# A change to a kernel

A Trainium2 kernel in Tile for eight cores. Each change is traced through the code before it is run; then its result is given, and at the end why.

## The inputs

From the reference program:

~~~python
kernel_name = 'mk_adaln_d1_jaxref_r4_a8c630'
_drawn_inputs = setup_float32
def setup_float32(seed: int=0):
    np.random.seed(seed)
    _w = jnp.asarray
    def _L0_attn_setup():
        import jax, jax.numpy as jnp
        import numpy as np
        B, S, DIM = (2, 512, 256)
        H, DH = (16, 64)
        WIN = 128
        key = jax.random.key(0)
        k1, k2, k3 = jax.random.split(key, 3)
        x = jax.random.normal(k1, (B, S, DIM), dtype=jnp.float32)
        Wqkv = jax.random.normal(k2, (DIM, 3 * H * DH), dtype=jnp.float32) * DIM ** (-0.5)
        Wout = jax.random.normal(k3, (H * DH, DIM), dtype=jnp.float32) * (H * DH) ** (-0.5)
        return {'x': x, 'Wqkv': Wqkv, 'Wout': Wout}
    _L0_attn_in = _L0_attn_setup()
    def _L0_ffn_setup():
        import math
        import jax, jax.numpy as jnp
        import numpy as np
        B, L, D, FF, E, K = (4, 512, 256, 1024, 8, 2)
        CAPACITY_FACTOR = 1.25
        T = B * L
        CAP = math.ceil(CAPACITY_FACTOR * T * K / E)
        key = jax.random.key(0)
        ks = jax.random.split(key, 7)
        return {'h': jax.random.normal(ks[0], (B, L, D), dtype=jnp.float32), 'gate_w': 0.02 * jax.random.normal(ks[1], (E, D), dtype=jnp.float32), 'gate_b': jnp.zeros((E,), dtype=jnp.float32), 'W1': 0.02 * jax.random.normal(ks[2], (E, D, FF), dtype=jnp.float32), 'b1': jnp.zeros((E, FF), dtype=jnp.float32), 'W2': 0.02 * jax.random.normal(ks[3], (E, FF, D), dtype=jnp.float32), 'b2': jnp.zeros((E, D), dtype=jnp.float32)}
    _L0_ffn_in = _L0_ffn_setup()
    _L0_c = _w((lambda *s: np.random.randn(*s).astype(np.float32) * 0.05)(2, 256))
    _L0_wmod = _w((lambda *s: np.random.randn(*s).astype(np.float32) * 0.05)(256, 6 * 256) * 256 ** (-0.5))
    _d = {'L0_attn_x': _L0_attn_in['x'], 'L0_attn_Wqkv': _L0_attn_in['Wqkv'], 'L0_attn_Wout': _L0_attn_in['Wout'], 'L0_ffn_gate_w': _L0_ffn_in['gate_w'], 'L0_ffn_gate_b': _L0_ffn_in['gate_b'], 'L0_ffn_W1': _L0_ffn_in['W1'], 'L0_ffn_b1': _L0_ffn_in['b1'], 'L0_ffn_W2': _L0_ffn_in['W2'], 'L0_ffn_b2': _L0_ffn_in['b2'], 'L0_c': _L0_c, 'L0_wmod': _L0_wmod}
    _x0 = _d['L0_attn_x']
    _d['L0_attn_x'] = jax.random.normal(jax.random.fold_in(jax.random.key(0), 1), (2, 2048, 256), dtype=_x0.dtype)
    del _x0
    return _d
def setup_float32(seed=0):
    import zlib
    import numpy as np
    out = dict(_drawn_inputs(seed))
    spreads = {'L0_ffn_gate_b': (0.0, 0.8), 'L0_ffn_b1': (0.0, 0.8), 'L0_ffn_b2': (0.0, 0.8)}
    factors = {'L0_ffn_gate_w': 5.811, 'L0_ffn_W1': 7.522, 'L0_ffn_W2': 6.024}
    for name, (base, spread) in spreads.items():
        noise = np.random.default_rng([zlib.crc32(name.encode()), seed]).standard_normal(out[name].shape)
        drawn = base * np.exp(spread * noise) if base else spread * noise
        out[name] = jnp.asarray(drawn.astype(out[name].dtype))
    for name, factor in factors.items():
        out[name] = (out[name] * factor).astype(out[name].dtype)
    return out
def setup_inputs():
    return {k: jnp.asarray(v).astype(jnp.bfloat16) for k, v in setup_float32(0).items()}
~~~

## The kernel

This version passes the check below.

~~~python
import concourse.bass as bass
import concourse.tile as tile
from concourse import mybir
BF = mybir.dt.bfloat16
HF = mybir.dt.float16
F32 = mybir.dt.float32
U32 = mybir.dt.uint32
I32 = mybir.dt.int32
ACTF = mybir.ActivationFunctionType
ALU = mybir.AluOpType
AX = mybir.AxisListType
ENG = mybir.EngineType
CAP = 640.0
def input_shard_spec():
    return {
        "L0_attn_x": ("core_a", None, None),
        "L0_c": ("core_a", None),
    }
def kernel(tc, ins, outs):
    nc = tc.nc
    x = ins["L0_attn_x"]
    Wqkv, Wout = ins["L0_attn_Wqkv"], ins["L0_attn_Wout"]
    gate_w, gate_b = ins["L0_ffn_gate_w"], ins["L0_ffn_gate_b"]
    W1, b1, W2, b2 = ins["L0_ffn_W1"], ins["L0_ffn_b1"], ins["L0_ffn_W2"], ins["L0_ffn_b2"]
    c, wmod = ins["L0_c"], ins["L0_wmod"]
    out = outs[0]
    pid_s = nc.sync.partition_id()
    pid_v = nc.vector.partition_id()
    q_s = pid_s % 4
    with tc.sbuf_pool(name="const", bufs=1) as cp, tc.sbuf_pool(name="work", bufs=2) as wp, \
            tc.psum_pool(name="ps", bufs=1) as pp:
        bufs = {"s": 4, "a": 3, "acc": 1}
        def psum(tag, shape, dt, name):
            return pp.tile(shape, dt, name=name, tag=tag, bufs=bufs[tag])
        nc.scalar.preload_act_table_set("natural_log_exp_and_others")
        x_sb = cp.tile([128, 5, 256], BF, name="x_sb")
        hs = ((q_s * 4 + 15) % 16) * 128
        nc.sync.dma_start(out=x_sb[:, 0, :], in_=x[0, bass.ds(hs, 128), :])
        nc.sync.dma_start(out=x_sb[:, 1:5, :], in_=x[0, bass.ds(q_s * 512, 512), :].rearrange("(n p) d -> p n d", p=128))
        cT = cp.tile([128, 2], BF, name="cT")
        nc.scalar.dma_start(out=cT[:], in_=c[0, :].rearrange("(k p) -> p k", p=128))
        wmod_sb = cp.tile([128, 2, 1536], BF, name="wmod_sb")
        wmod_r = wmod[:, :].rearrange("(k p) e -> p k e", p=128)
        nc.sync.dma_start(out=wmod_sb[:, :, 0:512], in_=wmod_r[:, :, 0:512])
        wqkv_sb = cp.tile([128, 2, 3072], BF, name="wqkv_sb")
        for j in (2, 1, 0):
            nc.sync.dma_start(out=wqkv_sb[:, :, j * 1024:(j + 1) * 1024],
                              in_=Wqkv[:, j * 1024:(j + 1) * 1024].rearrange("(k p) e -> p k e", p=128))
        nc.sync.dma_start(out=wmod_sb[:, :, 512:1536], in_=wmod_r[:, :, 512:1536])
        wout_sb = cp.tile([128, 8, 256], BF, name="wout_sb")
        nc.sync.dma_start(out=wout_sb[:], in_=Wout[:, :].rearrange("(k p) e -> p k e", p=128))
        gw8 = cp.tile([8, 256], BF, name="gw8")
        nc.sync.dma_start(out=gw8[:], in_=gate_w[:, :])
        gbias = cp.tile([128, 8], BF, name="gbias")
        nc.sync.dma_start(out=gbias[:], in_=gate_b[:].rearrange("(o e) -> o e", o=1).to_broadcast([128, 8]))
        b1n = cp.tile([128, 128], BF, name="b1n")
        nc.gpsimd.memset(b1n[64:128, :], 0.0)
        nc.sync.dma_start(out=b1n[0:64, :], in_=b1[:, :].rearrange("e (f p) -> (e f) p", p=128))
        b2n = cp.tile([8, 256], BF, name="b2n")
        nc.sync.dma_start(out=b2n[:], in_=b2[:, :])
        w1_sb = cp.tile([128, 8, 2, 1024], BF, name="w1_sb")
        w2_sb = cp.tile([128, 8, 8, 256], BF, name="w2_sb")
        for e in range(8):
            nc.sync.dma_start(out=w1_sb[:, e], in_=W1[e].rearrange("(k p) f -> p k f", p=128))
            nc.sync.dma_start(out=w2_sb[:, e], in_=W2[e].rearrange("(k p) d -> p k d", p=128))
        ones_f = cp.tile([128, 128], F32, name="ones_f")
        nc.gpsimd.memset(ones_f[:], 1.0)
        ident = cp.tile([128, 128], F32, name="ident")
        nc.gpsimd.affine_select(out=ident[:], in_=ones_f[:], compare_op=ALU.is_equal, fill=0.0, base=0,
                                pattern=[[-1, 128]], channel_multiplier=1)
        ident_h = cp.tile([128, 128], HF, name="ident_h")
        nc.vector.tensor_copy(ident_h[:], ident[:])
        ident_b = cp.tile([128, 128], BF, name="ident_b")
        nc.vector.tensor_copy(ident_b[:], ident[:])
        ones_b = cp.tile([128, 128], BF, name="ones_b")
        nc.vector.memset(ones_b[:], 1.0)
        tri_b = cp.tile([128, 128], BF, name="tri_b")
        nc.gpsimd.affine_select(out=tri_b[:], in_=ones_b[:], compare_op=ALU.is_ge, fill=0.0, base=0,
                                pattern=[[1, 128]], channel_multiplier=-1)
        iota8 = cp.tile([128, 8], F32, name="iota8")
        nc.gpsimd.iota(iota8[:], pattern=[[1, 8]], base=0, channel_multiplier=0, allow_small_or_imprecise_dtypes=True)
        iotaS = cp.tile([128, 512], HF, name="iotaS")
        nc.gpsimd.iota(iotaS[:], pattern=[[1, 512]], base=1, channel_multiplier=0, allow_small_or_imprecise_dtypes=True)
        iota1 = cp.tile([128, 256], HF, name="iota1")
        nc.gpsimd.iota(iota1[:], pattern=[[1, 256]], base=1, channel_multiplier=0, allow_small_or_imprecise_dtypes=True)
        ptab = cp.tile([128, 8], F32, name="ptab")
        nc.vector.memset(ptab[:], 1.0)
        nc.vector.memset(ptab[:, 0:1], 0.0)
        nc.vector.memset(ptab[:, 4:5], 0.0)
        flag = cp.tile([128, 1], F32, name="flag")
        nc.vector.tensor_copy(flag[:], ptab[:, bass.ds(pid_v, 1)])
        lt_i = cp.tile([128, 8, 8], F32, name="lt_i")
        nc.vector.memset(lt_i[:], 0.0)
        for j in range(1, 8):
            nc.vector.memset(lt_i[:, j, 0:j], 1.0)
        ltm = cp.tile([128, 8], F32, name="ltm")
        nc.vector.tensor_copy(ltm[:], lt_i[:].rearrange("p j r -> p (j r)")[:, bass.ds(pid_v * 8, 8)])
        eps_t = cp.tile([128, 1], F32, name="eps_t")
        nc.vector.memset(eps_t[:], 1e-5)
        wz = cp.tile([128, 512], BF, name="wz")
        nc.vector.memset(wz[:], 0.0)
        wps_ = psum("s", [128, 512], F32, "warm")
        for i in range(13):
            nc.tensor.matmul(wps_[:], lhsT=wz[:, 0:128], rhs=wz[:], start=True, stop=True)
        ce = cp.tile([128, 2], F32, name="ce")
        nc.scalar.activation(out=ce[:], in_=cT[:], func=ACTF.Exp, scale=-1.0)
        nc.vector.tensor_scalar(out=ce[:], in0=ce[:], scalar1=1.0, scalar2=None, op0=ALU.add)
        nc.vector.reciprocal(out=ce[:], in_=ce[:])
        sc = cp.tile([128, 2], F32, name="sc")
        nc.vector.tensor_tensor(out=sc[:], in0=cT[:], in1=ce[:], op=ALU.mult)
        scB = cp.tile([128, 2, 128], BF, name="scB")
        nc.vector.tensor_copy(scB[:], sc[:].unsqueeze(2).to_broadcast([128, 2, 128]))
        modT = cp.tile([128, 6, 2], F32, name="modT")
        def mod_cols(m0, m1):
            modp = psum("a", [128, 512], F32, "modp")
            for m in range(m0, m1):
                for k in range(2):
                    nc.tensor.matmul(modp[:, m:m + 1], lhsT=wmod_sb[:, k, m * 128:(m + 1) * 128], rhs=scB[:, k, 0:1],
                                     start=(k == 0), stop=(k == 1))
            nc.vector.tensor_copy(modT[:].rearrange("p a b -> p (a b)")[:, m0:m1], modp[:, m0:m1])
        mod_cols(0, 4)
        sa, sb = modT[:, 0, :], modT[:, 3, :]
        ca1 = cp.tile([128, 2], F32, name="ca1")
        cb1 = cp.tile([128, 2], F32, name="cb1")
        nc.vector.tensor_scalar(out=ca1[:], in0=modT[:, 1, :], scalar1=1.0, scalar2=None, op0=ALU.add)
        def gate(out_, in_, shape, name):
            sg = wp.tile(shape, F32, name="sg" + name, bufs=1)
            nc.vector.tensor_scalar(out=sg[:], in0=in_, scalar1=0.0, scalar2=None, op0=ALU.is_ge)
            nc.vector.tensor_scalar(out=sg[:], in0=sg[:], scalar1=2.0, scalar2=-1.0, op0=ALU.mult, op1=ALU.add)
            ab = wp.tile(shape, F32, name="ab" + name, bufs=1)
            nc.vector.tensor_tensor(out=ab[:], in0=in_, in1=sg[:], op=ALU.mult)
            nc.vector.tensor_scalar(out=ab[:], in0=ab[:], scalar1=0.25, scalar2=None, op0=ALU.max)
            nc.vector.tensor_tensor(out=out_, in0=ab[:], in1=sg[:], op=ALU.mult)
        def rows_gate(gi, name):
            gp = psum("a", [128, 512], F32, "gp")
            for k in range(2):
                nc.tensor.matmul(gp[:, 0:256], lhsT=scB[:, k, :], rhs=wmod_sb[:, k, gi * 256:(gi + 1) * 256],
                                 start=(k == 0), stop=(k == 1))
            g = cp.tile([128, 256], F32, name=name)
            gate(g[:], gp[:, 0:256], [128, 256], "r")
            return g
        def rstd(var_ap, n, tag):
            rs = wp.tile([128, n], F32, name="rs", tag=tag)
            nc.scalar.activation(out=rs[:], in_=var_ap, func=ACTF.Ln, bias=eps_t[:, 0:1])
            nc.scalar.activation(out=rs[:], in_=rs[:], func=ACTF.Exp, scale=-0.5)
            return rs
        st1 = cp.tile([128, 5, 6], F32, name="st1")
        mv1 = cp.tile([128, 5, 2], F32, name="mv1")
        h_n = cp.tile([128, 5, 256], HF, name="h_n")
        hT = cp.tile([128, 2, 640], HF, name="hT")
        def ln1(i0, i1):
            for i in range(i0, i1):
                nc.vector.bn_stats(out=st1[:, i, :], in_=x_sb[:, i, :])
            for i in range(i0, i1):
                nc.vector.bn_aggr(out=mv1[:, i, :], in_=st1[:, i, :])
            rs1 = rstd(mv1[:, i0:i1, 1], i1 - i0, "rs1%d" % i0)
            for i in range(i0, i1):
                nc.vector.tensor_scalar(out=h_n[:, i, :], in0=x_sb[:, i, :], scalar1=mv1[:, i, 0:1], scalar2=rs1[:, i - i0:i - i0 + 1],
                                        op0=ALU.subtract, op1=ALU.mult)
        def ln1_tr(i0, i1):
            for k in range(2):
                tp = psum("a", [128, 512], HF, "tp")
                for i in range(i0, i1):
                    nc.tensor.transpose(tp[:, (i - i0) * 128:(i - i0 + 1) * 128], h_n[:, i, k * 128:(k + 1) * 128], ident_h[:])
                dst, src = hT[:, k, i0 * 128:i1 * 128], tp[:, 0:(i1 - i0) * 128]
                if k == 0:
                    nc.scalar.activation(out=dst, in_=src, func=ACTF.Identity, scale=ca1[:, k:k + 1], bias=sa[:, k:k + 1])
                else:
                    nc.vector.tensor_scalar(out=dst, in0=src, scalar1=ca1[:, k:k + 1], scalar2=sa[:, k:k + 1],
                                            op0=ALU.mult, op1=ALU.add)
        ln1(0, 3)
        ln1_tr(0, 3)
        qT = cp.tile([128, 8, 512], HF, name="qT", tag="kq")
        kT = cp.tile([128, 8, 640], HF, name="kT")
        v_sb = cp.tile([128, 5, 16, 65], HF, name="v_sb")
        nc.gpsimd.memset(v_sb[:, :, :, 64:65], 1.0)
        nc.gpsimd.tensor_scalar(out=v_sb[:, 0, :, 64:65], in0=v_sb[:, 0, :, 64:65], scalar1=flag[:, 0:1], scalar2=None,
                                op0=ALU.mult)
        def v_half(j, hf):
            ps = psum("a", [128, 512], F32, "vps")
            for k in range(2):
                nc.tensor.matmul(ps[:], lhsT=hT[:, k, j * 128:(j + 1) * 128],
                                 rhs=wqkv_sb[:, k, 2048 + hf * 512:2048 + (hf + 1) * 512], start=(k == 0), stop=(k == 1))
            dst = v_sb[:, j, hf * 8:hf * 8 + 8, 0:64]
            src = ps[:].rearrange("p (h d) -> p h d", d=64)
            if j == 0:
                nc.vector.tensor_scalar(out=dst, in0=src, scalar1=flag[:, 0:1], scalar2=None, op0=ALU.mult)
            elif hf == 0:
                nc.vector.tensor_copy(dst, src)
            else:
                nc.scalar.copy(out=dst, in_=src)
        def qk_pair(hf, p):
            q0 = 256 * hf
            ps = psum("a", [128, 512], F32, "qps")
            for k in range(2):
                nc.tensor.matmul(ps[:, 0:256], lhsT=wqkv_sb[:, k, p * 128:(p + 1) * 128], rhs=hT[:, k, 128 + q0:384 + q0],
                                 start=(k == 0), stop=(k == 1))
            nc.scalar.copy(out=qT[:, p, q0:q0 + 256], in_=ps[:, 0:256])
            k0, k1 = (0, 384) if hf == 0 else (384, 640)
            ps = psum("a", [128, 512], F32, "kps")
            for k in range(2):
                nc.tensor.matmul(ps[:, 0:k1 - k0], lhsT=wqkv_sb[:, k, 1024 + p * 128:1024 + (p + 1) * 128], rhs=hT[:, k, k0:k1],
                                 start=(k == 0), stop=(k == 1))
            nc.vector.tensor_copy(kT[:, p, k0:k1], ps[:, 0:k1 - k0])
        rec_all = cp.tile([128, 2, 8, 2, 2], F32, name="rec_all")
        def attn_scores(hf, p):
            pss = [psum("s", [128, 512], F32, "sps%d" % h) for h in range(2)]
            for (j, i0, i1, s0) in ((0, 0, 1, 0), (1, 0, 2, 1), (2, 1, 2, 3)):
                for h in range(2):
                    r = slice(h * 64, h * 64 + 64)
                    nc.tensor.matmul(pss[h][:, s0 * 128:(s0 + i1 - i0) * 128],
                                     lhsT=kT[r, p, (2 * hf + j) * 128:(2 * hf + j + 1) * 128],
                                     rhs=qT[r, p, (2 * hf + i0) * 128:(2 * hf + i1) * 128], start=True, stop=True)
            pt = wp.tile([128, 2, 2, 2, 128], HF, name="pt", bufs=4)
            for h in range(2):
                nc.scalar.activation(out=pt[:, h].rearrange("p b c d -> p (b c d)"), in_=pss[h][:], func=ACTF.Exp, scale=0.125)
            for b in range(2):
                sgn = 1 if b == 0 else -1
                nc.gpsimd.affine_select(out=pt[:, :, :, b, :], in_=pt[:, :, :, b, :], compare_op=ALU.is_ge, fill=0.0,
                                        base=(-1 if b == 0 else 0), pattern=[[0, 2], [0, 2], [-sgn, 128]],
                                        channel_multiplier=sgn)
            return pt
        def attn_av(hf, p, pt):
            ops = psum("a", [128, 2, 2, 65], F32, "ops")
            for i in range(2):
                for h in range(2):
                    for b in range(2):
                        nc.tensor.matmul(ops[:, i, h, :], lhsT=pt[:, h, i, b, :],
                                         rhs=v_sb[:, 2 * hf + i + b, 2 * p + h, :], start=(b == 0), stop=(b == 1))
            rec = rec_all[:, hf, p].unsqueeze(3)
            nc.vector.reciprocal(out=rec, in_=ops[:, :, :, 64:65])
            o = wp.tile([128, 2, 128], HF, name="o", bufs=4)
            nc.vector.tensor_tensor(out=o[:].rearrange("q i (h d) -> q i h d", d=64),
                                    in0=ops[:, :, :, 0:64], in1=rec.to_broadcast([128, 2, 2, 64]), op=ALU.mult)
            return o
        def attn_tr(hf, p, o):
            tp = psum("a", [128, 256], HF, "otp")
            for i in range(2):
                nc.tensor.transpose(tp[:, i * 128:(i + 1) * 128], o[:, i, :], ident_h[:])
            oT = wp.tile([128, 256], HF, name="oT", bufs=4)
            if p % 2 == 0:
                nc.scalar.copy(out=oT[:], in_=tp[:])
            else:
                nc.vector.tensor_copy(oT[:], tp[:])
            return oT
        def attn_proj(p, oT, acc):
            for i in range(2):
                nc.tensor.matmul(acc[:, i, :], lhsT=oT[:, i * 128:(i + 1) * 128], rhs=woutg[:, p, :],
                                 start=(p == 0 and i == 0), stop=(p == 7 and i == 1), skip_group_check=True)
        gwm = cp.tile([128, 2, 8], F32, name="gwm")
        cstB = cp.tile([128, 8], F32, name="cstB")
        b1f = cp.tile([128, 8, 8], F32, name="b1f")
        b2g = cp.tile([8, 256], BF, name="b2g")
        woutg = cp.tile([128, 8, 256], HF, name="woutg")
        cbR = cp.tile([128, 256], F32, name="cbR")
        sbR = cp.tile([128, 256], F32, name="sbR")
        def prep_rows():
            gp = psum("a", [128, 512], F32, "gp")
            for j, gi in enumerate((4, 3)):
                for k in range(2):
                    nc.tensor.matmul(gp[:, j * 256:j * 256 + 256], lhsT=scB[:, k, :], rhs=wmod_sb[:, k, gi * 256:(gi + 1) * 256],
                                     start=(k == 0), stop=(k == 1))
            nc.vector.tensor_scalar(out=cbR[:], in0=gp[:, 0:256], scalar1=1.0, scalar2=None, op0=ALU.add)
            nc.vector.tensor_copy(sbR[:], gp[:, 256:512])
            gb = rows_gate(5, "gb_b")
            nc.vector.tensor_tensor(out=b2g[:], in0=b2n[:], in1=gb[0:8, :], op=ALU.mult)
            return gb
        def prep_gate():
            ps = psum("a", [128, 512], BF, "gwp")
            gwTf = wp.tile([128, 2, 8], F32, name="gwTf", bufs=1)
            sbB = wp.tile([128, 2, 128], F32, name="sbB", bufs=1)
            for k in range(2):
                nc.tensor.transpose(ps[:, k * 8:(k + 1) * 8], gw8[:, k * 128:(k + 1) * 128], ident_b[0:8, 0:8])
            nc.vector.tensor_copy(gwTf[:].rearrange("p a b -> p (a b)"), ps[:, 0:16])
            for k in range(2):
                nc.vector.tensor_scalar(out=gwm[:, k, :], in0=gwTf[:, k, :], scalar1=cb1[:, k:k + 1], scalar2=None, op0=ALU.mult)
            nc.vector.tensor_copy(sbB[:], sb.unsqueeze(2).to_broadcast([128, 2, 128]))
            ps2 = psum("a", [128, 512], F32, "cstp")
            for k in range(2):
                nc.tensor.matmul(ps2[:, 0:8], lhsT=sbB[:, k, :], rhs=gwTf[:, k, :], start=(k == 0), stop=(k == 1))
            nc.vector.tensor_tensor(out=cstB[:], in0=ps2[:, 0:8], in1=gbias[:], op=ALU.add)
            ps3 = psum("a", [128, 512], BF, "bp")
            nc.tensor.transpose(ps3[:, 0:128], b1n[:], ident_b[:])
            nc.vector.tensor_copy(b1f[:].rearrange("p a b -> p (a b)"), ps3[:, 0:64])
        x1 = cp.tile([128, 4, 256], F32, name="x1")
        h2n = cp.tile([128, 4, 256], F32, name="h2n")
        h2b = cp.tile([128, 4, 256], BF, name="h2b")
        lg = cp.tile([128, 4, 8], F32, name="lg")
        def post(hf, acc):
            bl = slice(2 * hf, 2 * hf + 2)
            nc.vector.tensor_tensor(out=x1[:, bl, :], in0=acc[:], in1=x_sb[:, 1 + 2 * hf:3 + 2 * hf, :], op=ALU.add)
            yield
            st = wp.tile([128, 2, 6], F32, name="st")
            mv = wp.tile([128, 2, 2], F32, name="mv")
            for i in range(2):
                nc.vector.bn_stats(out=st[:, i, :], in_=x1[:, 2 * hf + i, :])
                yield
            for i in range(2):
                nc.vector.bn_aggr(out=mv[:, i, :], in_=st[:, i, :])
            yield
            rs2 = wp.tile([128, 2], F32, name="rs2")
            nc.scalar.activation(out=rs2[:], in_=mv[:, :, 1], func=ACTF.Ln, bias=eps_t[:, 0:1])
            yield
            nc.scalar.activation(out=rs2[:], in_=rs2[:], func=ACTF.Exp, scale=-0.5)
            yield
            yield
            for i in range(2):
                nc.vector.tensor_scalar(out=h2n[:, 2 * hf + i, :], in0=x1[:, 2 * hf + i, :], scalar1=mv[:, i, 0:1],
                                        scalar2=rs2[:, i:i + 1], op0=ALU.subtract, op1=ALU.mult)
                yield
            hm_ = wp.tile([128, 2, 256], F32, name="hmod", bufs=1)
            nc.gpsimd.tensor_tensor(out=hm_[:], in0=h2n[:, bl, :], in1=cbR[:].unsqueeze(1).to_broadcast([128, 2, 256]), op=ALU.mult)
            nc.gpsimd.tensor_tensor(out=h2b[:, bl, :], in0=hm_[:], in1=sbR[:].unsqueeze(1).to_broadcast([128, 2, 256]), op=ALU.add)
            yield
            tq = psum("a", [128, 512], F32, "tq")
            for i in range(2):
                for k in range(2):
                    nc.tensor.transpose(tq[:, (2 * i + k) * 128:(2 * i + k + 1) * 128], h2n[:, 2 * hf + i, k * 128:(k + 1) * 128], ident[:])
            yield
            h2T = wp.tile([128, 512], F32, name="h2T", bufs=1)
            nc.scalar.copy(out=h2T[:], in_=tq[:])
            yield
            yield
            yield
            lp = psum("a", [128, 512], F32, "lp")
            for i in range(2):
                for k in range(2):
                    nc.tensor.matmul(lp[:, i * 8:i * 8 + 8], lhsT=h2T[:, (2 * i + k) * 128:(2 * i + k + 1) * 128], rhs=gwm[:, k, :],
                                     start=(k == 0), stop=(k == 1))
            yield
            yield
            nc.vector.tensor_tensor(out=lg[:, bl, :], in0=lp[:, 0:16].rearrange("p (i e) -> p i e", i=2),
                                    in1=cstB[:].unsqueeze(1).to_broadcast([128, 2, 8]), op=ALU.add)
            yield
        m8 = cp.tile([128, 4, 8], F32, name="m8")
        ix = cp.tile([128, 4, 8], U32, name="ix")
        oh = cp.tile([128, 4, 3, 8], BF, name="oh")
        slot = cp.tile([128, 4, 2], F32, name="slot")
        prb = cp.tile([128, 4, 2], F32, name="prb")
        cc_ = [cp.tile([128, 3, 24], F32, name="cc%d" % h) for h in range(2)]
        nb = [cp.tile([128, 2, 8], I32, name="nb%d" % h) for h in range(2)]
        zero8 = cp.tile([128, 8], F32, name="zero8")
        nc.vector.memset(zero8[:], 0.0)
        def routing(hf):
            bl = slice(2 * hf, 2 * hf + 2)
            for i in range(2 * hf, 2 * hf + 2):
                nc.vector.max(out=m8[:, i, :], in_=lg[:, i, :])
            yield
            for i in range(2 * hf, 2 * hf + 2):
                nc.vector.max_index(out=ix[:, i, :], in_max=m8[:, i, :], in_values=lg[:, i, :])
            yield
            nc.vector.tensor_tensor(out=oh[:, bl, 0:2, :], in0=ix[:, bl, 0:2].unsqueeze(3).to_broadcast([128, 2, 2, 8]),
                                    in1=iota8[:].unsqueeze(1).unsqueeze(1).to_broadcast([128, 2, 2, 8]), op=ALU.is_equal)
            yield
            nc.vector.tensor_tensor(out=oh[:, bl, 2, :], in0=oh[:, bl, 0, :], in1=oh[:, bl, 1, :], op=ALU.add)
            yield
            yield
            ps = psum("a", [128, 512], F32, "cps")
            f = lambda i: oh[:, 2 * hf + i].rearrange("p c e -> p (c e)")
            nc.tensor.matmul(ps[:, 48:72], lhsT=ones_b[:], rhs=f(0), start=True, stop=False)
            nc.tensor.matmul(ps[:, 48:72], lhsT=ones_b[:], rhs=f(1), start=False, stop=True)
            nc.tensor.matmul(ps[:, 0:24], lhsT=tri_b[:], rhs=f(0), start=True, stop=True)
            nc.tensor.matmul(ps[:, 24:48], lhsT=ones_b[:], rhs=f(0), start=True, stop=False)
            nc.tensor.matmul(ps[:, 24:48], lhsT=tri_b[:], rhs=f(1), start=False, stop=True)
            yield
            yield
            cc = cc_[hf]
            nc.vector.tensor_copy(cc[:].rearrange("p i f -> p (i f)"), ps[:, 0:72])
            yield
            n_e = cc[:, 2, 16:24]
            nc.vector.tensor_scalar(out=nb[hf][:, 0, :], in0=n_e, scalar1=1.0, scalar2=None, op0=ALU.max)
            inc = wp.tile([128, 8], F32, name="inc")
            nc.vector.tensor_tensor_scan(out=inc[:], data0=n_e, data1=zero8[:], initial=0.0, op0=ALU.add, op1=ALU.add)
            yield
            nc.vector.tensor_tensor(out=nb[hf][:, 1, :], in0=inc[:], in1=n_e, op=ALU.subtract)
            nc.vector.tensor_tensor(out=inc[:], in0=inc[:], in1=n_e, op=ALU.subtract)
            yield
            sl = wp.tile([128, 2, 8], F32, name="sl")
            nc.vector.tensor_tensor(out=sl[:], in0=cc[:, 0:2, 16:24], in1=inc[:].unsqueeze(1).to_broadcast([128, 2, 8]), op=ALU.add)
            yield
            sl2 = wp.tile([128, 2, 2, 8], F32, name="sl2")
            nc.vector.tensor_tensor(out=sl2[:], in0=sl[:].unsqueeze(2).to_broadcast([128, 2, 2, 8]), in1=oh[:, bl, 0:2, :], op=ALU.mult)
            yield
            nc.vector.tensor_reduce(out=slot[:, bl, :], in_=sl2[:], op=ALU.add, axis=AX.X)
            yield
        def probs():
            ex = wp.tile([128, 4, 8], F32, name="ex", bufs=1)
            nc.vector.tensor_tensor(out=ex[:], in0=m8[:], in1=m8[:, :, 0:1].to_broadcast([128, 4, 8]), op=ALU.subtract)
            yield
            nc.scalar.activation(out=ex[:], in_=ex[:], func=ACTF.Exp)
            yield
            yield
            se = wp.tile([128, 4, 1], F32, name="se", bufs=1)
            nc.vector.tensor_reduce(out=se[:], in_=ex[:], op=ALU.add, axis=AX.X)
            yield
            nc.vector.reciprocal(out=se[:], in_=se[:])
            yield
            nc.vector.tensor_tensor(out=prb[:], in0=ex[:, :, 0:2], in1=se[:].to_broadcast([128, 4, 2]), op=ALU.mult)
            yield
        ybT = [cp.tile([128, 2, 768], BF, name="ybT%d" % h) for h in range(2)]
        ytiles = []
        engs = {"pe": (nc.tensor, ENG.PE), "act": (nc.scalar, ENG.Activation), "dve": (nc.vector, ENG.DVE)}
        one_i = cp.tile([1, 2], I32, name="one_i")
        nc.vector.memset(one_i[:], 1)
        nc.vector.memset(one_i[:, 1:2], 256)
        why = "constants, or counts and bases of 256 tokens"
        consts = {key: nc.values_load_multi_w_load_instructions(one_i[0:1, :], engines=[et], min_val=1, max_val=256,
                                                                skip_runtime_bounds_check_because=why)[1]
                  for key, (_, et) in engs.items()}
        def y_psum(tag):
            y = psum(tag, [128, 2, 256], F32, "y_" + tag)
            nc.tensor.matmul(y[:].rearrange("p a b -> p (a b)"), lhsT=wz[:, 0:128], rhs=wz[:], start=True, stop=True)
            ytiles.append(y)
        chain = []
        def fill():
            while chain:
                try:
                    next(chain[0])
                    return
                except StopIteration:
                    chain.pop(0)
        class Experts:
            def __init__(self, hf):
                self.hf = hf
                self.shp = {}
                self.ohe, self.xg, self.hm = {}, {}, {}
            def load(self):
                hf = self.hf
                self.posr = wp.tile([128, 2, 8], F32, name="posr")
                nc.vector.tensor_tensor(out=self.posr[:], in0=cc_[hf][:, 0:2, 16:24], in1=oh[:, 2 * hf:2 * hf + 2, 2, :], op=ALU.mult)
                ld = lambda r, et, lo, hi: nc.values_load_multi_w_load_instructions(
                    nb[hf][0:1, r, :], engines=[et], min_val=lo, max_val=hi, skip_runtime_bounds_check_because=why)[1]
                self.ns = {key: ld(0, engs[key][1], 1, 256) for key in ("dve", "pe", "act")}
                self.base = ld(1, ENG.Activation, 0, 512)
            def pick(self, e):
                for key in ("dve", "pe", "act"):
                    eng = engs[key][0]
                    one, step = consts[key]
                    n = self.ns[key][e]
                    r = (e % 4) * 2
                    self.shp[key, e] = eng.shape_register(r)
                    if key == "act":
                        eng.move_shape([self.shp[key, e]], [[(one, n)]])
                    elif key == "pe":
                        self.shp["pe0", e] = eng.shape_register(r + 1)
                        eng.move_shape([self.shp[key, e], self.shp["pe0", e]], [[(one, n)], [(0, n)]])
                    else:
                        self.shp["dve2", e] = eng.shape_register(r + 1)
                        eng.move_shape([self.shp[key, e], self.shp["dve2", e]], [[(one, n)], [(step, 2), (one, n)]])
                sdve = self.shp["dve", e]
                self.ohe[e] = []
                for i in range(2):
                    o = wp.tile([128, 256], BF, name="ohe%d" % i, bufs=3)
                    nc.vector.tensor_scalar(out=o[:].shape_from_register(sdve), in0=iota1[:].shape_from_register(sdve),
                                            scalar1=self.posr[:, i, e:e + 1], scalar2=None, op0=ALU.is_equal)
                    self.ohe[e].append(o)
            def gather(self, e):
                hf, spe = self.hf, self.shp["pe", e]
                ps = psum("a", [128, 2, 256], F32, "xps")
                ohe = self.ohe.pop(e)
                for k in range(2):
                    for i in range(2):
                        nc.tensor.matmul(ps[:, k, :].shape_from_register(spe), lhsT=h2b[:, 2 * hf + i, k * 128:(k + 1) * 128],
                                         rhs=ohe[i][:].shape_from_register(spe), start=(i == 0), stop=(i == 1))
                xg = wp.tile([128, 2, 256], BF, name="xg", bufs=3)
                s2 = self.shp["dve2", e]
                nc.vector.tensor_copy(xg[:].shape_from_register(s2), ps[:].shape_from_register(s2))
                self.xg[e] = xg
            def mm1(self, e, f0):
                spe, sact, sdve2 = self.shp["pe", e], self.shp["act", e], self.shp["dve2", e]
                xg = self.xg[e]
                hm = self.hm.setdefault(e, [])
                for f in (f0, f0 + 2):
                    o = psum("s", [128, 2, 256], F32, "hps")
                    on_act = f == f0
                    for j in range(2):
                        for k in range(2):
                            nc.tensor.matmul(o[:, j, :].shape_from_register(spe), lhsT=w1_sb[:, e, k, (f + j) * 128:(f + j + 1) * 128],
                                             rhs=xg[:, k, :].shape_from_register(spe), start=(k == 0), stop=(k == 1 and on_act))
                        if not on_act:
                            c0 = e * 8 + f + j
                            nc.tensor.matmul(o[:, j, :].shape_from_register(spe), lhsT=b1n[:],
                                             rhs=ident_b[:, c0:c0 + 1].to_broadcast([128, 256]).shape_from_register(self.shp["pe0", e]),
                                             start=False, stop=True)
                    m = wp.tile([128, 2, 256], BF, name="hm%d" % f, bufs=2)
                    if on_act:
                        for j in range(2):
                            nc.scalar.activation(out=m[:, j, :].shape_from_register(sact), in_=o[:, j, :].shape_from_register(sact),
                                                 func=ACTF.Relu, bias=b1f[:, e, f + j:f + j + 1])
                            fill()
                    else:
                        nc.vector.tensor_scalar(out=m[:].shape_from_register(sdve2), in0=o[:].shape_from_register(sdve2),
                                                scalar1=0.0, scalar2=None, op0=ALU.max)
                        fill()
                        fill()
                    hm += [m[:, 0, :], m[:, 1, :]]
            def mm2(self, e, k):
                spe, hm = self.shp["pe", e], self.hm[e]
                for f in range(8):
                    nc.tensor.matmul(ytiles[e % 2][:, k, :].shape_from_register(spe), lhsT=w2_sb[:, e, f, k * 128:(k + 1) * 128],
                                     rhs=hm[f].shape_from_register(spe), start=(f == 0), stop=(f == 7))
            def store(self, e):
                nc.scalar.copy(out=ybT[self.hf][:, :, bass.ds(self.base[e], 256)], in_=ytiles[e % 2][:])
            def step(self, e):
                if e + 2 < 8:
                    self.pick(e + 2)
                if e + 1 < 8:
                    self.gather(e + 1)
                if e < 8:
                    self.mm1(e, 0)
                if 0 <= e - 2:
                    self.store(e - 2)
                if 0 <= e - 1 < 8:
                    self.mm2(e - 1, 0)
                if e < 8:
                    self.mm1(e, 4)
                if 0 <= e - 1 < 8:
                    self.mm2(e - 1, 1)
            def finish(self):
                self.step(8)
                self.store(7)
        every = cp.tile([128, 8, 16], F32, name="every")
        cw = cp.tile([128, 4, 2], F32, name="cw")
        def exchange_counts():
            cnt2 = cp.tile([128, 16], F32, name="cnt2")
            nc.vector.tensor_tensor(out=cnt2[:], in0=cc_[0][:, 2, 0:16], in1=cc_[1][:, 2, 0:16], op=ALU.add)
            with tc.collective(replica_groups=[list(range(8))], shared_outs=[every[:]], sems=1) as cc:
                (recv,) = cc.sems
                inc = cc.remote_dma_broadcast_einops(every[:], cnt2[:], remote_sem=recv, repeat="R p f -> S p R f")
                cc.wait_inc(recv, inc, acquire=[every[:]])
            yield
        wsum = cp.tile([128, 4, 8], BF, name="wsum")
        def keep_weights():
            base = cp.tile([128, 16], F32, name="base")
            ev2 = cp.tile([128, 16, 8], F32, name="ev2")
            nc.vector.tensor_tensor(out=ev2[:], in0=every[:].rearrange("p r f -> p f r"),
                                    in1=ltm[:].unsqueeze(1).to_broadcast([128, 16, 8]), op=ALU.mult)
            yield
            nc.vector.tensor_reduce(out=base[:], in_=ev2[:], op=ALU.add, axis=AX.X)
            yield
            base1 = cp.tile([128, 16], F32, name="base1")
            nc.vector.tensor_tensor(out=base1[:], in0=base[:], in1=cc_[0][:, 2, 0:16], op=ALU.add)
            pos = cp.tile([128, 4, 16], F32, name="pos")
            for hf, b in ((0, base), (1, base1)):
                nc.vector.tensor_tensor(out=pos[:, 2 * hf:2 * hf + 2, :], in0=cc_[hf][:, 0:2, 0:16],
                                        in1=b[:].unsqueeze(1).to_broadcast([128, 2, 16]), op=ALU.add)
                yield
            nc.vector.scalar_tensor_tensor(out=pos[:], in0=pos[:], scalar=CAP, in1=oh[:, :, 0:2, :].rearrange("p i c e -> p i (c e)"),
                                           op0=ALU.is_le, op1=ALU.mult)
            yield
            nc.vector.tensor_reduce(out=cw[:], in_=pos[:].rearrange("p i (c e) -> p i c e", c=2), op=ALU.add, axis=AX.X)
            yield
            nc.vector.tensor_tensor(out=cw[:], in0=cw[:], in1=prb[:], op=ALU.mult)
            yield
            ws = wp.tile([128, 4, 2, 8], F32, name="ws", bufs=1)
            nc.vector.tensor_tensor(out=ws[:], in0=oh[:, :, 0:2, :], in1=cw[:].unsqueeze(3).to_broadcast([128, 4, 2, 8]), op=ALU.mult)
            yield
            nc.vector.tensor_tensor(out=wsum[:], in0=ws[:, :, 0, :], in1=ws[:, :, 1, :], op=ALU.add)
            yield
        ohT = [cp.tile([128, 4, 256], BF, name="ohT%d" % h) for h in range(2)]
        wsT = [cp.tile([8, 256], BF, name="wsT%d" % h) for h in range(2)]
        def weights(hf):
            ohs = wp.tile([128, 2, 512], BF, name="ohw", bufs=1)
            oht = wp.tile([128, 2, 512], BF, name="ohw2", bufs=1)
            for i in range(2):
                b = 2 * hf + i
                nc.vector.tensor_scalar(out=ohs[:, i, :], in0=iotaS[:], scalar1=slot[:, b, 0:1], scalar2=cw[:, b, 0:1], op0=ALU.is_equal, op1=ALU.mult)
                yield
                nc.vector.tensor_scalar(out=oht[:, i, :], in0=iotaS[:], scalar1=slot[:, b, 1:2], scalar2=cw[:, b, 1:2], op0=ALU.is_equal, op1=ALU.mult)
                yield
                nc.vector.tensor_tensor(out=ohs[:, i, :], in0=ohs[:, i, :], in1=oht[:, i, :], op=ALU.add)
                yield
            yield
            for j in range(2):
                wps = psum("a", [128, 2, 256], BF, "wps")
                for s in range(2):
                    for i in range(2):
                        q = 2 * j + s
                        nc.tensor.transpose(wps[:, s, i * 128:(i + 1) * 128], ohs[:, i, q * 128:(q + 1) * 128], ident_b[:])
                yield
                yield
                nc.scalar.copy(out=ohT[hf][:, 2 * j:2 * j + 2, :], in_=wps[:])
                yield
            wps = psum("a", [8, 256], BF, "wps8")
            for i in range(2):
                nc.tensor.transpose(wps[:, i * 128:(i + 1) * 128], wsum[:, 2 * hf + i, :], ident_b[:])
            yield
            yield
            nc.vector.tensor_copy(wsT[hf][:], wps[:])
            yield
        res = [cp.tile([128, 2, 256], BF, name="res%d" % h) for h in range(2)]
        def combine(hf):
            yb = wp.tile([128, 4, 256], BF, name="yb", bufs=1)
            for j in range(2):
                yt = psum("a", [128, 2, 256], BF, "ytp")
                for s in range(2):
                    for k in range(2):
                        q = 2 * j + s
                        nc.tensor.transpose(yt[:, s, k * 128:(k + 1) * 128], ybT[hf][:, k, q * 128:(q + 1) * 128], ident_b[:])
                yield
                nc.vector.tensor_tensor(out=yb[:, 2 * j:2 * j + 2, :], in0=yt[:], in1=gb_b[:].unsqueeze(1).to_broadcast([128, 2, 256]), op=ALU.mult)
                yield
            yield
            for i in range(2):
                ps = psum("a", [128, 256], F32, "fps")
                nc.tensor.matmul(ps[:], lhsT=wsT[hf][:, i * 128:(i + 1) * 128], rhs=b2g[:], start=True, stop=False)
                for s in range(4):
                    nc.tensor.matmul(ps[:], lhsT=ohT[hf][:, s, i * 128:(i + 1) * 128], rhs=yb[:, s, :], start=False, stop=(s == 3))
                yield
                yield
                nc.vector.tensor_tensor(out=res[hf][:, i, :], in0=ps[:], in1=x1[:, 2 * hf + i, :], op=ALU.add)
                yield
        of = out[:, :, :].rearrange("b s d -> (b s) d").rearrange("(r i p) d -> p r i d", r=8, p=128)
        def send(hf):
            fin = cp.tile([128, 8, 512], BF, name="fin%d" % hf, tag="wqkv_sb" if hf == 0 else "kq")
            with tc.collective(replica_groups=[list(range(8))], shared_outs=[fin[:]], sems=1) as cc:
                (recv,) = cc.sems
                inc = cc.remote_dma_broadcast_einops(fin[:], res[hf][:].rearrange("p i d -> p (i d)"), remote_sem=recv, repeat="R p f -> S p R f")
                cc.wait_inc(recv, inc, acquire=[fin[:]])
            for i in range(2):
                nc.sync.dma_start(out=of[:, :, 2 * hf + i, :], in_=fin[:, :, i * 256:(i + 1) * 256])
        for j in range(3):
            for h in range(2):
                v_half(j, h)
        seq = [(hf, p) for hf in range(2) for p in range(8)]
        pts, os_, oTs, accs = {}, {}, {}, {}
        N = len(seq)
        def at(t):
            if t + 1 < N:
                qk_pair(*seq[t + 1])
            if t < N:
                pts[t] = attn_scores(*seq[t])
            u = t - 2
            if 0 <= u < N:
                os_[u] = attn_av(*seq[u], pts.pop(u))
            u = t - 3
            if 0 <= u < N:
                oTs[u] = attn_tr(*seq[u], os_.pop(u))
            u = t - 4
            if 0 <= u < N:
                hf, p = seq[u]
                if p == 0:
                    accs[hf] = psum("acc", [128, 2, 256], F32, "acc")
                attn_proj(p, oTs.pop(u), accs[hf])
        ex0, ex1 = Experts(0), Experts(1)
        def emit(g, n=1000):
            for _ in range(n):
                if next(g, "end") == "end":
                    return
        with tc.manual_schedule(engines={ENG.PE}):
            qk_pair(0, 0)
            for t in range(16):
                if t == 1:
                    mod_cols(4, 12)
                    nc.vector.tensor_scalar(out=cb1[:], in0=modT[:, 4, :], scalar1=1.0, scalar2=None, op0=ALU.add)
                    ga_b = rows_gate(2, "ga_b")
                    for q in range(2):
                        nc.gpsimd.tensor_tensor(out=woutg[:, 4 * q:4 * q + 4, :], in0=wout_sb[:, 4 * q:4 * q + 4, :],
                                                in1=ga_b[:].unsqueeze(1).to_broadcast([128, 4, 256]), op=ALU.mult)
                if t == 2:
                    prep_gate()
                    gb_b = prep_rows()
                if t == 3:
                    ln1(3, 5)
                    ln1_tr(3, 5)
                if 4 <= t < 8:
                    v_half(3 + (t - 4) // 2, t % 2)
                if t == 14:
                    emit(p0, 4)
                if t == 15:
                    emit(p0)
                at(t)
                if t == 11:
                    p0 = post(0, accs[0])
                    emit(p0, 9)
        p0 = routing(0)
        with tc.manual_schedule(engines={ENG.PE, ENG.DVE, ENG.Activation}):
            emit(p0, 5)
            at(16)
            emit(p0)
            at(17)
            ex0.load()
            ex0.pick(0)
            ex0.pick(1)
            ex0.gather(0)
            y_psum("a")
            at(18)
            ex0.pick(2)
            ex0.gather(1)
            ex0.mm1(0, 0)
            at(19)
            chain.extend([post(1, accs[1]), routing(1), probs(), exchange_counts()])
            ex0.mm1(0, 4)
            y_psum("acc")
            for e in range(1, 8):
                ex0.step(e)
            while chain:
                fill()
            ex1.load()
            ex1.pick(0)
            ex0.step(8)
            ex1.pick(1)
            ex1.gather(0)
            ex0.store(7)
            chain.extend([keep_weights(), weights(0), weights(1), combine(0)])
            for e in range(8):
                ex1.step(e)
                if e == 6:
                    while chain:
                        fill()
                    send(0)
            ex1.finish()
            emit(combine(1))
        send(1)
~~~

## The check

Each version is built for the chip and then run in the instruction-level simulator with its race detector on. The run must end, and the outputs must be finite and agree with the reference within bounds. A version can fail by a data race, a semaphore race, a deadlock, NaN or inf, wrong values, a read of memory that it has not written, or a refusal by the build. The simulator fills memory that was never written with NaN and refuses most reads of bytes that still belong to an earlier tile. Tile gives a tile its slot at its first write; tiles of one tag take their slots in the order in which the code first writes them, while other ready work may be reordered; a deadlock over slots is found when the kernel is built.

## Change 1, to the kernel above

~~~diff
--- before.py
+++ after.py
@@ -247,6 +247,60 @@
             for i in range(2):
                 nc.tensor.matmul(acc[:, i, :], lhsT=oT[:, i * 128:(i + 1) * 128], rhs=woutg[:, p, :],
                                  start=(p == 0 and i == 0), stop=(p == 7 and i == 1), skip_group_check=True)
+        fmask = cp.tile([128, 1], F32, name="fmask")
+        nc.vector.tensor_scalar(out=fmask[:], in0=flag[:], scalar1=-1.0, scalar2=1e30, op0=ALU.add, op1=ALU.mult)
+        one_c = cp.tile([128, 1], F32, name="one_c")
+        nc.vector.memset(one_c[:], 1.0)
+        def sums_in_range(hf):
+            rec = rec_all[:, hf].rearrange("p a b c -> p (a b c)")
+            cl = wp.tile([128, 32], F32, name="cl", bufs=1)
+            nc.vector.tensor_scalar(out=cl[:], in0=rec, scalar1=1.0 / 32768.0, scalar2=64.0, op0=ALU.max, op1=ALU.min)
+            eq = wp.tile([128, 32], F32, name="eq", bufs=1)
+            nc.vector.tensor_tensor(out=eq[:], in0=cl[:], in1=rec, op=ALU.is_equal)
+            yield
+            ps = psum("a", [1, 32], F32, "okp")
+            nc.tensor.matmul(ps[:], lhsT=one_c[:], rhs=eq[:], start=True, stop=True)
+            yield
+            ok = wp.tile([1, 1], I32, name="ok")
+            nc.vector.tensor_reduce(out=ok[:], in_=ps[:], op=ALU.min, axis=AX.X)
+            yield
+            yield nc.values_load_multi_w_load_instructions(ok[0:1, 0:1], min_val=0, max_val=128,
+                                                           skip_runtime_bounds_check_because="a count of 128 rows")[1][0]
+        def attend_safe(hf, acc):
+            for p in range(8):
+                o = wp.tile([128, 2, 128], HF, name="o", bufs=4)
+                for i in range(2):
+                    for h in range(2):
+                        r = slice(h * 64, h * 64 + 64)
+                        kb = 2 * hf + i
+                        sp = psum("s", [128, 256], F32, "ssp")
+                        nc.tensor.matmul(sp[:], lhsT=qT[r, p, kb * 128:(kb + 1) * 128], rhs=kT[r, p, kb * 128:(kb + 2) * 128],
+                                         start=True, stop=True)
+                        ss = wp.tile([128, 256], F32, name="ss", bufs=1)
+                        nc.vector.tensor_copy(ss[:], sp[:])
+                        if kb == 0:
+                            nc.vector.tensor_scalar(out=ss[:, 0:128], in0=ss[:, 0:128], scalar1=fmask[:, 0:1], scalar2=None, op0=ALU.add)
+                        for base, sgn in ((-1, 1), (128, -1)):
+                            nc.gpsimd.affine_select(out=ss[:], in_=ss[:], compare_op=ALU.is_ge, fill=-1e30, base=base,
+                                                    pattern=[[sgn, 256]], channel_multiplier=-sgn)
+                        mx = wp.tile([128, 1], F32, name="mx")
+                        nc.vector.tensor_reduce(out=mx[:], in_=ss[:], op=ALU.max, axis=AX.X)
+                        nc.vector.tensor_scalar(out=mx[:], in0=mx[:], scalar1=-0.125, scalar2=None, op0=ALU.mult)
+                        pe = wp.tile([128, 256], HF, name="pe", bufs=1)
+                        nc.scalar.activation(out=pe[:], in_=ss[:], func=ACTF.Exp, scale=0.125, bias=mx[:, 0:1])
+                        tp = psum("a", [128, 256], HF, "ptp")
+                        for b in range(2):
+                            nc.tensor.transpose(tp[:, b * 128:(b + 1) * 128], pe[:, b * 128:(b + 1) * 128], ident_h[:])
+                        ptt = wp.tile([128, 2, 128], HF, name="ptt", bufs=1)
+                        nc.vector.tensor_copy(ptt[:].rearrange("p a b -> p (a b)"), tp[:])
+                        ops = psum("a", [128, 65], F32, "sops")
+                        for b in range(2):
+                            nc.tensor.matmul(ops[:], lhsT=ptt[:, b, :], rhs=v_sb[:, kb + b, 2 * p + h, :], start=(b == 0), stop=(b == 1))
+                        rc = wp.tile([128, 1], F32, name="rc")
+                        nc.vector.reciprocal(out=rc[:], in_=ops[:, 64:65])
+                        nc.vector.tensor_scalar(out=o[:, i, h * 64:h * 64 + 64], in0=ops[:, 0:64], scalar1=rc[:, 0:1], scalar2=None,
+                                                op0=ALU.mult)
+                attn_proj(p, attn_tr(hf, p, o), acc)
         gwm = cp.tile([128, 2, 8], F32, name="gwm")
         cstB = cp.tile([128, 8], F32, name="cstB")
         b1f = cp.tile([128, 8, 8], F32, name="b1f")
@@ -670,7 +724,15 @@
                 if t == 15:
                     emit(p0)
                 at(t)
+                if t == 9:
+                    g0 = sums_in_range(0)
+                    emit(g0, 2)
+                if t == 10:
+                    emit(g0, 1)
+                    ok0 = next(g0)
                 if t == 11:
+                    with tc.If(ok0 < 128, preferred_fallthrough_block=False):
+                        attend_safe(0, accs[0])
                     p0 = post(0, accs[0])
                     emit(p0, 9)
         p0 = routing(0)
@@ -679,16 +741,22 @@
             at(16)
             emit(p0)
             at(17)
+            g1 = sums_in_range(1)
+            emit(g1, 1)
             ex0.load()
             ex0.pick(0)
             ex0.pick(1)
             ex0.gather(0)
             y_psum("a")
             at(18)
+            emit(g1, 2)
+            ok1 = next(g1)
             ex0.pick(2)
             ex0.gather(1)
             ex0.mm1(0, 0)
             at(19)
+            with tc.If(ok1 < 128, preferred_fallthrough_block=False):
+                attend_safe(1, accs[1])
             chain.extend([post(1, accs[1]), routing(1), probs(), exchange_counts()])
             ex0.mm1(0, 4)
             y_psum("acc")
~~~

### Trace

1. The hunks, in order.
   - Hunk 1 adds `fmask` and `one_c` to `cp`. `sums_in_range` adds `cl`, `eq`, `ok` and a PSUM tile `okp` of tag "a". `attend_safe` adds `ss`, `mx`, `pe`, `ptt`, `rc`, further `o` and `oT` tiles, and PSUM tiles on "s" and "a", and rewrites `acc`.
   - Hunk 2 calls the check for half 0 at t=9 and t=10, and places an `If` at t=11 before `post(0, ...)`.
   - Hunk 3 does the same for half 1 after `at(17)`, `at(18)` and `at(19)`.

2. Does the check read a complete `rec_all`? `attn_av` runs for u = t-2. Half 0 is u=0..7, so `at(9)` writes the last reciprocal, and `g0` is created after it. Half 1 ends at u=15 in `at(17)`, and `g1` follows. `rec_all[:, hf]` is [128,8,2,2], which "p a b c -> p (a b c)" makes [128,32], the shape of `cl` and `eq`. Every element has its writer first.

3. Generator counts. The first next issues `cl` and `eq`, the second the matmul, the third the reduce, the fourth the load. `emit(g0, 2)`, `emit(g0, 1)`, `next(g0)` makes four. `emit(g1, 1)`, `emit(g1, 2)`, `next(g1)` makes four. `ok0` and `ok1` are therefore the values, not None.

4. Operands of the check. `lhsT=one_c[:]` [128,1] and `rhs=eq[:]` [128,32] give [1,32], all fp32, like the fp32 matmul into `lp`. The reduce reads one PSUM tensor on VectorE and writes I32 to SBUF with `op=ALU.min`. It selects a value and accumulates nothing, and a count of at most 128 is exact. The load without `engines=` supplies the branching engines; its default is not printed.

5. Which way does the branch go? Scores times 0.125 have a spread near 1, so a full row sums to a few hundred and its reciprocal lies inside [1/32768, 64]. The first row of a sequence (flag 0) sees only itself: exp of about a unit normal, far from 1/64 in practice. All 32 columns should count 128, so the body should be skipped. If it is taken, its values matter, which step 6 tests.

6. Values in `attend_safe`. The partition is the query q, the free index c=0..255. The first select keeps c-q-1 >= 0, the second 128+q-c >= 0. The old path keeps k > q in the previous block and k <= q in its own: the same set. `fmask` is (flag-1)*1e30, which removes the halo only where flag is 0. The diagonal always survives, so the maximum is finite and the sum at least about 1. For kb=3, `kT` columns 384:640 and `qT` columns 384:512 are in range; `v_sb` block kb+b reaches 4. The mathematics agrees with the other path.

7. `acc`. `attn_proj` for u=7 runs in `at(11)`, for u=15 in `at(19)`; each `If` follows. In the body p=0, i=0 has start, clearing the bits over the whole bank; i=1 then finds clear bits and overwrites, as the Trainium skill's PSUM page says of a matmul without `first_mm`. `post` reads `acc` afterwards, so Tile orders it behind both writers. Skipped, the first result stands, already written.

8. Can the body run out of slots in `o`? At t=11, `o` of u=9 waits for `attn_tr` in `at(12)`, after the `If`. If slots rotated strictly, the fourth new `o` would wait for that reader, a cycle. Slots come from a free pool instead: `y_psum("a")` holds one "a" bank for the whole expert phase while others circulate. Three `o` slots remain, each released by its own `attn_tr`. `oT` of u=8 likewise leaves three.

9. PSUM banks: 4+3+1 = 8, unchanged. At the second `If`, `y_psum("a")` holds one "a" bank and two remain. The body needs `ptp`, then `sops`, then `otp`, each with its readers printed in the body. The "s" tiles from `mm1(0, 0)` have their readers before the `If`. `okp` in half 0 spans `at(10)` while the other tiles use two banks, and its reduce depends only on its matmul. No wait points forward to an instruction behind the branch.

10. SBUF space, in bytes per partition with small tiles rounded up to 32.
    - `cp`: `x_sb` to `wout_sb` 25088, then through `b2n` 26432, `w1_sb`/`w2_sb` bring 91968, constants through `wz` 96992, through `hT` 103008, `qT`/`kT`/`v_sb` 131840, through `sbR` with `ga_b` and `gb_b` 141152, `x1`/`h2n`/`h2b` 151392, routing state 152768, `ybT` and `one_i` 158944, count and weight state 160512, `ohT`/`wsT`/`res` 167680. `fin` reuses two tags.
    - `wp`: gates and `rs` 2176, `pt`/`o`/`oT` 12288, `gwTf`/`sbB` 1088, `post` tiles 4352, routing, probability and `posr` tiles 736, `ohe`/`xg` 6144, `hm` 8192, `ws`, `ohw`, `ohw2`, `yb` 6400: 41376.
    - Before: 209056. New: `ss` 1024, `pe` 512, `ptt` 512, `cl` and `eq` 256, `ok`/`mx`/`rc` 192, `fmask`/`one_c` 64: 2560. After: 211616.
    - The limit is about 208 KiB, about 212,800. It fits by about 1,200 bytes; any coarser rounding would eat this, so it stays the narrowest place.

11. New operands in the body. GpSimd's `affine_select` touches only `ss` in SBUF. VectorE reads one PSUM tensor at a time. `tp` is HF for HF transposes, as in `attn_tr`. `bias=mx[:, 0:1]` is a [128,1] pointer. Exp is in the preloaded set. `qT[r]` and `kT[r]` start together at 0 or 64.

12. State across the branch. `self.ns`, shape registers and `consts` are set before the second `If` and used after it; nothing in the body moves a shape register. Both paths merge before `exchange_counts`, so every core reaches its collective. How `tc.If` behaves inside `manual_schedule`, and its `preferred_fallthrough_block`, are not printed.

13. Weighing: no race, missing writer or slot cycle was found, and the values agree on both paths. The riskiest new access is the rewrite of `acc` inside the branch, closed by `post` reading the same tile after it. The remaining danger is a build refusal from the margin of about 1,200 bytes or the branch's builder rules. The forecast is a pass.

Verdict before the run: it passes the check (chance of passing: 77 in 100).

### Result

The version deadlocked.

~~~text
concourse.bass_interp.DeadlockException: Deadlock detected!
Tile o_895 (needed by I-894, BassTileConditionalBlock from kernel.py::734) is waiting for a slot of tag 'o' (without tag= or offset=, a tile's tag is its name) of pool 'work' (bufs=4); only 1 of that tag's slots is held (by o_885), but this control-flow block can't start until as many are free as its body uses.
If the tiles on a line above must be live at the same time, raise bufs= for their tag or give some of them another tag.
Core 0, ins I-1807, InstTensorTensor from kernel.py::345 deadlocked waiting for instruction I-1806, InstMatmult from kernel.py::248 to complete in instruction I-1807
Core 0, ins I-1807, InstTensorTensor from kernel.py::345 deadlocked waiting for instruction I-1805, InstMatmult from kernel.py::248 to complete in instruction I-1807
Core 0, ins I-1810, InstBNStats from kernel.py::350 deadlocked waiting for instruction I-1807, InstTensorTensor from kernel.py::345 to complete in instruction I-1810
Core 0, ins I-1811, InstBNStats from kernel.py::350 deadlocked waiting for instruction I-1807, InstTensorTensor from kernel.py::345 to complete in instruction I-1811
Core 0, ins I-1812, InstBNStatsAggregate from kernel.py::353 deadlocked waiting for instruction I-1810, InstBNStats from kernel.py::350 to complete in instruction I-1812
Core 0, ins I-1813, InstBNStatsAggregate from kernel.py::353 deadlocked waiting for instruction I-1811, InstBNStats from kernel.py::350 to complete in instruction I-1813
Core 0, ins I-1815, InstActivation from kernel.py::356 deadlocked waiting for instruction I-1813, InstBNStatsAggregate from kernel.py::353 to complete in instruction I-1815
Core 0, ins I-1815, InstActivation from kernel.py::356 deadlocked waiting for instruction I-1812, InstBNStatsAggregate from kernel.py::353 to complete in instruction I-1815
[cut]
~~~

## Trying a fix

The message says the `If` (I-894), needing o_895, cannot start while o_885 holds one of four `o` slots. The body makes eight `o` tiles, enough to rotate through all four. o_885 is likely the `o` of u=9, written in `at(11)`; its `attn_tr` is in `at(12)`, behind the `If` in PE's manual order. Reusing tag `o` in `attend_safe` set this off. `oT` of u=8 blocks likewise until `attn_proj` in `at(12)`. At the second `If`, `y_psum("a")` holds one of three `a` slots that the body rotates through. A repair must leave the body's slots free at entry. `sgr` and `abr`, 1024 bytes each and idle after t=2, take the 512-byte body tiles without new SBUF; `y_psum("a")` can follow the branch, since `mm2` first needs it later.

~~~diff
--- before.py
+++ after.py
@@ -234,9 +234,9 @@
                                     in0=ops[:, :, :, 0:64], in1=rec.to_broadcast([128, 2, 2, 64]), op=ALU.mult)
             return o
-        def attn_tr(hf, p, o):
+        def attn_tr(hf, p, o, tag="oT", n=4):
             tp = psum("a", [128, 256], HF, "otp")
             for i in range(2):
                 nc.tensor.transpose(tp[:, i * 128:(i + 1) * 128], o[:, i, :], ident_h[:])
-            oT = wp.tile([128, 256], HF, name="oT", bufs=4)
+            oT = wp.tile([128, 256], HF, name="oT", tag=tag, bufs=n)
             if p % 2 == 0:
                 nc.scalar.copy(out=oT[:], in_=tp[:])
@@ -269,5 +269,5 @@
         def attend_safe(hf, acc):
             for p in range(8):
-                o = wp.tile([128, 2, 128], HF, name="o", bufs=4)
+                o = wp.tile([128, 2, 128], HF, name="o_safe", tag="sgr", bufs=1)
                 for i in range(2):
                     for h in range(2):
@@ -301,5 +301,5 @@
                         nc.vector.tensor_scalar(out=o[:, i, h * 64:h * 64 + 64], in0=ops[:, 0:64], scalar1=rc[:, 0:1], scalar2=None,
                                                 op0=ALU.mult)
-                attn_proj(p, attn_tr(hf, p, o), acc)
+                attn_proj(p, attn_tr(hf, p, o, "abr", 1), acc)
         gwm = cp.tile([128, 2, 8], F32, name="gwm")
         cstB = cp.tile([128, 8], F32, name="cstB")
@@ -748,5 +748,4 @@
             ex0.pick(1)
             ex0.gather(0)
-            y_psum("a")
             at(18)
             emit(g1, 2)
@@ -758,4 +757,5 @@
             with tc.If(ok1 < 128, preferred_fallthrough_block=False):
                 attend_safe(1, accs[1])
+            y_psum("a")
             chain.extend([post(1, accs[1]), routing(1), probs(), exchange_counts()])
             ex0.mm1(0, 4)
~~~

At each `If` no earlier `sgr` or `abr` tile awaits a later reader, and all three `a` and four `s` slots can drain. Inside the body, each single slot is released by the transposes or the projection before its next tile. SBUF stays at the traced 211616 bytes. The order of `ytiles` is unchanged. Remaining risks are builder rules for branches beside shape registers and faults that the deadlock hid; these keep the forecast below certainty. Chance of passing: 77 in 100.

The patched version passed the check.

The run confirms that the build accepts both `If` blocks, and that the version passes, once the body takes no `o` or `oT` slot and `y_psum("a")` follows the second `If`. It does not show whether either body was executed, since step 5 expects both to be skipped. It was not run on a chip. No run tested the `oT` hunk or the `y_psum("a")` hunk alone. The patch cures the fault for the check. It gives up rotation over four slots in the body. Own single-slot tags would add 1024 of the about 1,200 spare bytes.

## Why change 1 failed

The deciding rule stands in the message: a control-flow block "can't start until as many are free as its body uses". A slot whose release stands behind the block cannot come free in time, and recycling inside the body does not lower the demand.

Before the change no block asked for several `o` slots at once; each slot was freed by an ordinary later transpose.

On a chip. The build stops while the instructions are being ordered, so no program exists and nothing reaches a chip.

The trace in hindsight. Step 8 went wrong. It found the very reader, "`o` of u=9 waits for `attn_tr` in `at(12)`, after the `If`", and the cycle. It then closed them with "Three `o` slots remain, each released by its own `attn_tr`". That assumed that a block may start with three of four slots and recycle them inside.

Tile schedules everything inside an `If` as a discrete unit. Weighing the body's demand, up to `bufs=4`, against the three free slots would have shown the deadlock. The same step passes `oT` with the same argument, likely wrongly (not run alone).

Step 9 repeats the error at the second `If`: it counts two "a" banks as enough beside the one that `y_psum("a")` holds, while the body's many "a" tiles likely ask for three (not run alone). Its close, "No wait points forward to an instruction behind the branch", is false at the first `If` too: the slot of `o` of u=9 waits for just such an instruction. Step 13's "no ... slot cycle" falls with them. Step 10's first subtotal, 25088, leaves out 32 bytes and should be 25120; its later totals are right, and the slip plays no part in the deadlock.

To carry over. When a Tile `If` body allocates from a tag that code outside also uses, and all the tiles of that tag that it uses are its own, as here, count the slots the whole body uses (up to `bufs`) and require all of them free at the block's start. Any tile of that tag written before the block and last read after it makes a deadlock if the body needs its slot and that reader is held behind the block, as by PE's manual order here.
